# A change to a kernel

A Trainium2 kernel in raw Bass. Each change is traced through the code before it is run; then its result is given, and at the end why.

## The kernel

This version passes the check below. Parts that the changes do not touch are left out, as marked.

~~~python
from contextlib import ExitStack
import numpy as np
import concourse.bass as bass
from concourse import mybir
F32 = mybir.dt.float32
F32R = mybir.dt.float32r
U8 = mybir.dt.uint8
U32 = mybir.dt.uint32
ALU = mybir.AluOpType
ACT = mybir.ActivationFunctionType
AX_X = mybir.AxisListType.X
P = 128
# ... lines 13 to 15 left out
H = 16
HD = D // H
S = 12544
# ... lines 19 to 32 stand in the diff
NJ = S // SC
KT = SC // P
SW = SC // 2
# ... lines 36 to 48 left out
class Steps:
    def __init__(self, sem, names):
        self.sem, self.names, self.at = sem, names.split(), 0
    def done(self, ins, name):
        assert self.names[self.at] == name, (self.names[self.at], name)
        self.at += 1
        ins.then_inc(self.sem, 1)
    def wait(self, eng, name):
        eng.wait_ge(self.sem, self.names.index(name) + 1)
def wait_at(eng, sem, value):
    if isinstance(value, int) and value <= 0:
        return
    eng.wait_ge(sem, value)
# ... lines 62 to 64 left out
    before = n - 1
# ... lines 66 to 79 left out
def pack_columns(parts):
    at, out = 0, {}
    for name, width in parts:
# ... lines 83 to 105 left out
CONST_COLS, N_CONST = pack_columns([
    ("ident", P), ("same_head", P), ("shift_down", P), ("shift_up", P), ("sel_high", 4 * P), ("sel_low", 4 * P),
    ("iota", E), ("pair_rows", 2)])
HIST_COLS, N_HIST = pack_columns([
    ("W", KD * C2), ("W1", CT * P), ("W2", 1), ("b", CT), ("g", CT), ("beta", CT), ("b1", 1), ("b2", 1)])
L0_COLS, N_L0 = pack_columns([
    ("x_q", KD * D), ("x_k", KD * D), ("x_v", KD * D), ("x_proj", KD * D), ("kg1", CT * D), ("kg2", KD * H * 9),
    ("a_kvh", KD * 3 * D), ("a_q", KD * D), ("a_o", KD * D), ("gates", KD * (E + 1)), ("a_bq", KD),
    ("kg_g", D), ("kg_b", D), ("beta", D), ("ln_w", D), ("ln_b", D)])
L0_ROWS, N_ROWS0 = pack_columns([("kg_b1", D), ("kg_b2", H * 9), ("proj_b", D), ("a_kvh", 3 * D), ("a_bo", D)])
# ... lines 116 to 123 stand in the diff
    ("rms", D), ("gn_w", D), ("gn_b", D), ("u1", KD * 64), ("b1", FH // P), ("u2", FH // P * 64)])
L1_ROWS, N_ROWS1 = pack_columns([("b_gated", D), ("b_proj", D), ("b2", D)])
V_COLS, N_V = pack_columns([("v1", FH), ("v2", D)])
TABLE_COLS, N_TABLES = pack_columns([("cos", 2 * D), ("sin", 2 * D), ("decay", H * T)])
def constants():
    out = np.zeros((P, N_CONST), np.float32)
    def put(name, values):
        at, width = CONST_COLS[name]
        out[:, at:at + width] = values
# ... lines 133 to 149 left out
def tables():
    f = np.float32
    half = D // 2
    scale_vec = (np.arange(0, D, 2, dtype=f) + f(0.4 * D)) / f(1.4 * D)
    power = np.arange(-T // 2, T - T // 2, dtype=f) / f(128)
    scale = (scale_vec[None, :] ** power[:, None]).astype(f)
# ... lines 156 to 167 left out
def build_kernel(nc, ctx_t, x_in, mask_in, const_in, hist_in, l0_in, rows0_in, xw_in, x_bo_in, x_o_in, l1_in, rows1_in, v_in,
                 tables_in, out):
    with ExitStack() as outer:
        def sem(name):
            return outer.enter_context(nc.semaphore(name))
        def sb(name, shape, dt=F32, scope=outer):
            return scope.enter_context(nc.sbuf_tensor(name, shape, dt))
        bank = outer.enter_context(nc.psum_tensor("bank", [P, 8, 512], F32))
        const = sb("const", [P, N_CONST])
# ... lines 177 to 181 left out
        half_power = sb("half_power", [P, 2])
# ... lines 183 to 187 left out
        def part(tile, cols, name, k=None):
            at, width = cols[name]
            view = tile[:, at:at + width]
            return view if k is None else view.rearrange("p (k n) -> p k n", k=k)
        ident = part(const, CONST_COLS, "ident")
        same_head = part(const, CONST_COLS, "same_head")
# ... lines 194 to 203 stand in the diff
        w_high = sb("w_high", [P, KD, C2], F32R, scope=la)
        w_low = sb("w_low", [P, KD, C2], F32R, scope=la)
        w_mean = sb("w_mean", [P, KD], scope=la)
# ... lines 207 to 213 stand in the diff
        hc_low = sb("hc_low", [P, 2, KD, CH], F32R, scope=la)
# ... lines 215 to 231 stand in the diff
        keep = sb("keep", [P, T], scope=lb)
        hide = sb("hide", [P, T], scope=lb)
        q_blocks = sb("q_blocks", [P, KD, 8, T], scope=lb)
        kT = sb("kT", [P, KD, T], scope=lb)
        v0 = sb("v0", [P, D], scope=lb)
        att = sb("att", [P, 3, H, T + 2], scope=lb)
        conv = sb("conv", [P, H, T], scope=lb)
        tap_part = sb("tap_part", [P, H - DVE_HEADS, T], scope=lb)
        probT = sb("probT", [P, H, T], scope=lb)
# ... lines 241 to 247 stand in the diff
        kg_n = sb("kg_n", [P, D], scope=lb)
        kg_h = sb("kg_h", [P, D], scope=lb)
        kg_hT = sb("kg_hT", [P, KD, P], scope=lb)
        kern = sb("kern", [P, H, 9], scope=lb)
        kern_m = sb("kern_m", [P, H], scope=lb)
        s_max = sb("s_max", [P, H], scope=lb)
        s_sum = sb("s_sum", [P, H], scope=lb)
        o0 = sb("o0", [P, D], scope=lb)
        oT = sb("oT", [P, KD, T], scope=lb)
# ... lines 257 to 346 left out
        lf.close()
        v_hist = {name: part(hw, HIST_COLS, name) for name in HIST_COLS}
        w_raw = part(hw, HIST_COLS, "W", KD)
# ... lines 350 to 356 stand in the diff
        dve_s = Steps(sem("dve_steps"), DVE_STEPS)
        act_s = Steps(sem("act_steps"), ACT_STEPS)
# ... lines 359 to 369 stand in the diff
        c_max, c_red = sem("c_max"), sem("c_red")
        c_vt, c_val = sem("c_vt"), sem("c_val")
        c_new, c_nt, c_ntc = sem("c_new"), sem("c_nt"), sem("c_ntc")
        c_al, c_alx, c_rs, c_hm = sem("c_al"), sem("c_alx"), sem("c_rs"), sem("c_hm")
        c_a1 = sem("c_a1")
        c_q = [sem("c_q0"), sem("c_q1")]
        c_sc, c_exp = sem("c_sc"), sem("c_exp")
        c_wt, c_ev = sem("c_wt"), sem("c_ev")
        gates_passed = sem("gates_passed")
        c_ot, c_add = sem("c_ot"), sem("c_add")
        block = outer.enter_context(nc.Block())
        @block.sync
        def _(sp):
# ... lines 383 to 402 stand in the diff
            def load_ctx(j):
                wait_at(sp, c_high, j)
                wait_at(sp, c_low, j)
                sp.dma_start(s_raw[:, :, :], hist_src[:, :, bass.ds(j * SC, SC)]).then_inc(c_loaded, 16)
            for j in range(3):
                load_ctx(j)
            with sp.Fori(3, NJ) as j:
                load_ctx(j)
            sp.wait_ge(c_val, KT * NJ)
            sp.wait_ge(c_kl, 4 * NJ)
            for b in range(2):
                for q in range(4):
                    sp.wait_ge(c_stack[b][q], 48 * NJ // 2)
            sp.dma_start(w1[:, :], l1_in).then_inc(ld_l1, 16)
            sp.dma_start(rows1[:, :], rows1_in).then_inc(ld_l1, 16)
            sp.dma_start(v_w[:, :], v_in).then_inc(ld_l1, 16)
            sp.dma_start(x_o[:, :, :], x_o_in.rearrange("(k d) n -> d k n", d=HD)).then_inc(ld_xo, 16)
            sp.wait_ge(c_sc, PAIRS * (NJ - 1))
            sp.dma_start(tab[:, :], tables_in).then_inc(ld_l1, 16)
            dve_s.wait(sp, "x6")
            sp.dma_start(out, x[:, :]).then_inc(stored, 16)
            sp.wait_ge(stored, 16)
        @block.tensor
        def _(pe):
            def product(out_ap, pairs):
                for n, (lhs, rhs) in enumerate(pairs):
                    last = nc.tensor.matmul(out_ap, lhs, rhs, start=(n == 0), stop=(n == len(pairs) - 1))
                return last
            dve_s.wait(pe, "hist_constants")
# ... lines 432 to 440 stand in the diff
                    last = product(bank[:, 2 * b + half, (c % 2) * CH:(c % 2 + 1) * CH],
                                   [(w[:, k, cols], v[:, b, k]) for k in range(KD)
                                    for w, v in ((w_high, hc_high), (w_low, hc_high), (w_high, hc_low))])
                last.then_inc(h_proj, 1)
            def mean_square(n):
# ... lines 446 to 492 stand in the diff
                    last = nc.tensor.transpose(bank[:, at, k * P:(k + 1) * P], src[:, k * P:(k + 1) * P], ident)
                pe_s.done(last, name_out)
            def bias(rows, cols, name, lo=0, width=None):
                at, n = cols[name]
                width = n if width is None else width
                return (ones_row[0:1, :], rows[0:1, at + lo:at + lo + width])
            pe.wait_ge(ld_small, 32)
            pe.wait_ge(ld_l0, 16 * L0_PIECES)
# ... lines 501 to 604 left out
            def contract(r):
# ... lines 606 to 610 left out
                        last = nc.tensor.matmul(bank[:, 6 + n // 2, (n % 2) * D:(n % 2 + 1) * D], hid[:, r % 2, n],
                                                down[:, r * ER + n], start=True, stop=True)
                else:
# ... lines 614 to 619 stand in the diff
                for u in range(2 * r - 2, 2 * r):
                    if r == 1:
                        dve_s.wait(pe, "g_neg")
# ... lines 623 to 625 left out
                    keys_product(u // 4, u // 4, u % 4, at=u % 2)
# ... lines 627 to 631 left out
            pe.wait_ge(ld_xw, 32)
# ... lines 633 to 653 left out
            def turn_maxima(j, b):
                pe.wait_ge(c_new, j + 1)
                nc.tensor.transpose(bank[0:H, 7, 0:T], neg_max[:, b, :].bitcast(F32), ident).then_inc(c_nt, 1)
            def turn_sums(j, half):
                pe.wait_ge(c_ev, NG * j + 4 * half + 4)
# ... lines 659 to 667 left out
            def sums_read(j, half):
                return lambda: pe.wait_ge(c_add, 2 * j + half + 1)
# ... lines 670 to 685 left out
            def weigh(j, b, p):
# ... lines 687 to 689 left out
                for u in (2 * p, 2 * p + 1):
# ... lines 691 to 693 left out
                    for hh in range(2):
                        at = 32 * (2 * hh + k % 2)
# ... lines 696 to 767 left out
            pe.wait_ge(ld_xo, 16)
# ... lines 769 to 824 left out
            pe_s.done(product(bank[:, 5, 0:D], [(qT2[:, :], v2w), bias(rows1, L1_ROWS, "b2")]), "out6")
        @block.scalar
        def _(act):
            own = [0]
            def link(ins):
                own[0] += 1
                ins.then_inc(act_own, 1)
                act.wait_ge(act_own, own[0])
# ... lines 833 to 887 stand in the diff
            own[0] += 1
            act_s.done(A(v0[:, :], bank[:, 3, 0:D], ACT.Copy), "kv0")
            for n, name in ((0, "shift_down"), (1, "shift_up")):
                for b in range(4):
                    pe_s.wait(act, f"{name}{b}")
                    act_s.done(A(att[:, 2 * n, 4 * b:4 * b + 4, 1:T + 1],
                                 bank[:, b, :].rearrange("p (h t) -> p h t", t=T), ACT.Copy),
                               ("down0_", "up0_")[n] + str(b))
            dve_s.wait(act, "g_shift")
# ... lines 897 to 902 left out
            for h in range(H):
                if h == DVE_HEADS:
                    dve_s.wait(act, "s_max_rest")
                ins = A(conv[:, h, :], conv[:, h, :], ACT.Exp, bias=s_max[:, h:h + 1], accum_out=s_sum[:, h:h + 1])
# ... lines 907 to 918 left out
            def keys_high(j, b, n, u, at=7):
# ... lines 920 to 924 left out
                A(k_high[:, b, m, w * SW:(w + 1) * SW], bank[:, at, 0:SW], ACT.Identity,
                  bias=xb[:, m:m + 1]).then_inc(c_kh, 1)
            for r in range(E // ER + 1):
# ... lines 928 to 932 left out
                if r == 1:
                    act.wait_ge(ld_xw, 32)
# ... lines 935 to 937 left out
            def value_copy(j, b, k):
# ... lines 939 to 943 left out
                A(v, bank[:, 7, 0:D].rearrange("p (h c) -> p h c", c=HD), ACT.Copy).then_inc(c_val, 1)
            def exponentials(j, b, p):
                act.wait_ge(c_sc, PAIRS * j + p + 1)
                wait_at(act, c_wt, PAIRS * j + p - NPB + 1)
                A(prob[:, p % NPB, :, :], bank[:, bank_of(EXP_BANKS, p), :].rearrange("p (u t) -> p u t", u=2),
                  ACT.Exp).then_inc(c_exp, 1)
            def sums_copy(j, g):
                act.wait_ge(c_wt, PAIRS * j + (KT * g + KT - 1) // 2 + 1)
                wait_at(act, c_ot, 2 * (j - 1) + g // 4 + 1)
                A(o_part[:, g, :], bank[:, 2 + g % 2, 0:T], ACT.Copy).then_inc(c_ev, 1)
            def rescale(j):
                act.wait_ge(c_al, j + 1)
                wait_at(act, c_rs, j)
                A(alpha[:, :], alpha_log[:, :], ACT.Exp).then_inc(c_alx, 1)
# ... lines 958 to 988 left out
            b1 = part(w1, L1_COLS, "b1")
            for c in range(FH // P):
                ins = A(hT[:, c, :], bank[:, 2 + c // 4, (c % 4) * T:(c % 4 + 1) * T], ACT.Gelu_apprx_tanh,
                        bias=b1[:, c:c + 1])
            act_s.done(ins, "hT")
        @block.gpsimd
        def _(pool):
            TT = nc.gpsimd.tensor_tensor
            nc.gpsimd.memset(half_power[:, 0:1], -0.5).then_inc(pool_own, 1)
            pool_s.done(nc.gpsimd.memset(half_power[:, 1:2], 0.5), "half_power")
            pool.wait_ge(pool_own, 1)
            pool_s.wait(pool, "half_power")
            pool.wait_ge(ld_const, 16)
            def low_part(n, b):
                pool.wait_ge(h_high, n + 1)
# ... lines 1004 to 1027 stand in the diff
                pool_s.done(TT(to, of, half_power[:, which:which + 1].broadcast_to([P, n]), ALU.pow), name_out)
            power("var1", "rstd1", rstd[:, :], var_eps[:, :])
            power("var_kg", "rstd_kg", rstd[:, :], var_eps[:, :])
# ... lines 1031 to 1033 left out
            def link(ins):
                passed[0] += 1
                ins.then_inc(pool_own, 1)
                pool.wait_ge(pool_own, passed[0])
# ... lines 1038 to 1049 left out
            def context_low(j):
                pool.wait_ge(c_high, j + 1)
                TT(s_low[:, :, :], s_raw[:, :, :], s_high[:, :, :].bitcast(F32), ALU.subtract).then_inc(c_low, 1)
            def gate(number):
                wait_at(pool, gates_passed, number)
                TT(gate_cell[:, :], half_power[0:1, 0:1], half_power[0:1, 0:1], ALU.mult).then_inc(gates_passed, 1)
# ... lines 1056 to 1101 left out
        def _(dve):
            V = nc.vector
            own = [0]
            def link(ins):
                own[0] += 1
                ins.then_inc(dve_own, 1)
                dve.wait_ge(dve_own, own[0])
            def done(ins, name):
                dve_s.done(ins, name)
# ... lines 1111 to 1117 stand in the diff
            link(V.tensor_reduce(w_mean[:, :], w_raw, AX_X, ALU.add))
            link(V.tensor_scalar(w_mean[:, :], w_mean[:, :], 1.0 / C2, None, ALU.mult))
            link(V.tensor_tensor(w_centered[:, :, :], w_raw, w_mean[:, :].unsqueeze(2).broadcast_to([P, KD, C2]),
                                 ALU.subtract))
            link(V.tensor_copy(w_high[:, :, :], w_centered[:, :, :]))
            link(V.tensor_tensor(w_low[:, :, :], w_centered[:, :, :], w_high[:, :, :].bitcast(F32), ALU.subtract))
            link(V.tensor_copy(w2_wide[:, :], v_hist["W2"].broadcast_to([P, P])))
# ... lines 1125 to 1207 stand in the diff
                src = x if src is None else src
                link(V.bn_stats(stats6[:, :], src))
                link(V.bn_aggr(mv[:, :], stats6[:, :]))
                done(V.tensor_scalar(var_eps[:, :], mv[:, 1:2], LN_EPS, None, ALU.add), f"var{n}")
                pool_s.wait(dve, f"rstd{n}")
            def norm_turn(n):
                layer_norm(n, x[:, :])
                done(V.tensor_scalar(xn[:, :], x[:, :], mv[:, 0:1], rstd[:, :], ALU.subtract, ALU.mult), f"xn{n}")
# ... lines 1216 to 1219 left out
            dve.wait_ge(ld_small, 32)
# ... lines 1221 to 1229 left out
            def head_blocks(out, b, m, name=None):
                ins = V.tensor_tensor(out[:, m], b.unsqueeze(1).broadcast_to([P, 8, T]),
                                      head_col.unsqueeze(2).broadcast_to([P, 8, T]), ALU.mult)
                link(ins) if name is None else done(ins, name)
            head_blocks(q_blocks, bank[:, 1, 0:T], 0)
            head_blocks(q_blocks, bank[:, 1, T:2 * T], 1, "q_blocks0")
            for b in range(4):
                pe_s.wait(dve, f"scores0_{b}")
                done(V.scalar_tensor_tensor(out=att[:, 1, 4 * b:4 * b + 4, 1:T + 1],
                                            in0=bank[:, 4 + b, :].rearrange("p (h t) -> p h t", t=T), scalar=HD ** -0.5,
# ... lines 1240 to 1254 stand in the diff
            layer_norm("_kg", bank[:, 4, 0:D])
            link(V.tensor_scalar(kg_n[:, :], bank[:, 4, 0:D], mv[:, 0:1], rstd[:, :], ALU.subtract, ALU.mult))
            link(V.tensor_tensor(kg_n[:, :], kg_n[:, :], part(w0, L0_COLS, "kg_g"), ALU.mult))
            done(V.tensor_tensor(kg_n[:, :], kg_n[:, :], part(w0, L0_COLS, "kg_b"), ALU.add), "kg_n")
# ... lines 1259 to 1262 left out
            link(V.tensor_reduce(kern_m[:, :], kp, AX_X, ALU.max))
# ... lines 1264 to 1271 left out
            for tap in range(9):
                for h in range(DVE_HEADS):
                    src = att[:, tap // 3, h, tap % 3:tap % 3 + T]
                    if tap == 0:
                        ins = V.tensor_scalar(conv[:, h, :], src, kern[:, h, 0:1], None, ALU.mult)
                    else:
                        dve.wait_ge(dve_own, own[0] - DVE_HEADS + 1)
                        ins = V.scalar_tensor_tensor(out=conv[:, h, :], in0=src, scalar=kern[:, h, tap:tap + 1],
                                                     in1=conv[:, h, :], op0=ALU.mult, op1=ALU.add)
                    ins.then_inc(dve_own, 1)
                    own[0] += 1
            dve.wait_ge(dve_own, own[0])
# ... lines 1284 to 1304 left out
            dve.wait_ge(ld_xw, 32)
# ... lines 1306 to 1314 left out
            def keys_low(j, b, u, at=7):
                m, w = divmod(u, 2)
                dve.wait_ge(c_kh, 4 * j + u + 1)
                V.scalar_tensor_tensor(out=k_low[:, b, m, w * SW:(w + 1) * SW], in0=bank[:, at, 0:SW],
                                       scalar=xb[:, m:m + 1], in1=k_high[:, b, m, w * SW:(w + 1) * SW].bitcast(F32),
                                       op0=ALU.add, op1=ALU.subtract).then_inc(c_kl, 1)
# ... lines 1321 to 1323 left out
            link(V.tensor_tensor(h_beta[:, :], bank[:, 3, 0:D], part(w0, L0_COLS, "beta"), ALU.add))
# ... lines 1325 to 1366 left out
            def mix(r):
                pe_s.wait(dve, f"contract{r}")
                last = r == E // ER
                for n in range(1 if last else ER):
                    w = s_gate[:, :] if last else score[:, r * ER + n:r * ER + n + 1]
                    ins = V.scalar_tensor_tensor(out=x[:, :], in0=bank[:, 6 + n // 2, (n % 2) * D:(n % 2 + 1) * D],
# ... lines 1373 to 1407 left out
            def reduce_unit(j, v):
# ... lines 1409 to 1412 left out
                V.tensor_reduce(unit_max[:, h, w:w + 1], bank[:, bank_of(MAX_BANKS, v), 0:SW], AX_X, ALU.max, negate=True).then_inc(c_red, 1)
            def new_maxima(j, b, n):
# ... lines 1415 to 1423 left out
                V.tensor_tensor(alpha_log[:, :], neg_max[:, b, :].bitcast(F32), neg_max[:, 1 - b, :].bitcast(F32),
                                ALU.subtract).then_inc(c_al, 1)
# ... lines 1426 to 1434 left out
            def add_sums(j, half):
                dve.wait_ge(c_ot, 2 * j + half + 1)
                dve.wait_ge(c_rs, j + 1)
                wait_at(dve, c_add, 2 * j + half)
                a = acc[:, 4 * half:4 * half + 4]
                parts = bank[:, 7, :].rearrange("p (g q c) -> p g q c", g=4, q=4)
                V.tensor_tensor(a, a, parts[:, :, 0:4:2, 0:VW], ALU.add).then_inc(c_a1, 1)
                dve.wait_ge(c_a1, 2 * j + half + 1)
                V.tensor_tensor(a, a, parts[:, :, 1:4:2, 0:VW], ALU.add).then_inc(c_add, 1)
# ... lines 1444 to 1540 left out
def kernel(**inputs):
# ... lines 1542 to 1552 left out
    X, A, F = "L0_xattn_", "L0_attn_", "L0_ffn_"
# ... lines 1554 to 1557 left out
    l0 = np.concatenate([
        tiles(a[X + "Wq"]), tiles(a[X + "Wk"]), tiles(a[X + "Wv"]), tiles(a[X + "proj_W"]), tiles(a[X + "kg_W1"]),
        tiles(a[X + "kg_W2"]), tiles(kvh), tiles(a[A + "Wq"][:, by_head]), tiles(a[A + "Wo"][by_head, :]),
        tiles(np.concatenate([a[F + "Wg"].T, a[F + "Wsg"].T], 1)), column(a[A + "bq"][by_head]),
        row(a[X + "kg_ln_g"]), row(a[X + "kg_ln_b"]), row(a[A + "beta"][by_head]), row(a[A + "ln_w"][by_head]),
        row(a[A + "ln_b"][by_head])], 1)
    rows0 = np.concatenate([a[X + "kg_b1"], a[X + "kg_b2"], a[X + "proj_b"]]
                           + [a[A + n][by_head] for n in ("bk", "bv", "bh")] + [a[A + "bo"]])[None]
    ffn = np.concatenate([
# ... lines 1567 to 1574 stand in the diff
    xw = np.concatenate([tiles(a[C + "Wq"].T[:, order]), column(a[C + "bq"][order])], 1)
    l1 = np.concatenate([
        tiles(qkvff[:, :3 * D]), tiles(qkvff[:, 3 * D:]), tiles(a[R + "w_gated"].T), tiles(a[R + "w_proj"].T),
        tiles(a[R + "w_ff"].T), row(a[R + "rms_w"]), row(a[R + "gn_w"]), row(a[R + "gn_b"]), tiles(a[L + "U1"]),
        column(a[L + "b1"]), tiles(a[L + "U2"])], 1)
    rows1 = np.concatenate([a[R + "b_gated"], a[R + "b_proj"], a[L + "b2"]])[None]
    arrays = {
        "ctx_t": a["ctx_1024"][0].T, "x": a["x"][0], "mask": a["mask_SxS_bc0"].view(np.uint32), "const": constants(),
        "hist": hist, "l0": l0, "rows0": rows0, "xw": xw, "x_bo": a[C + "bo"][None], "x_o": a[C + "Wo"].T, "l1": l1, "rows1": rows1,
# ... lines 1584 to 1592 left out
~~~

## The check

Each version is built for the chip and then run in the instruction-level simulator with its race detector on. The run must end, and the outputs must be finite and agree with the reference within bounds. A version can fail by a data race, a semaphore race, a deadlock, NaN or inf, wrong values, a read of memory that it has not written, or a refusal by the build. The simulator fills memory that was never written with NaN and refuses most reads of bytes that still belong to an earlier tile.

## Change 1, to the kernel above

~~~diff
--- before.py
+++ after.py
@@ -19,14 +19,18 @@
 LN_EPS = 1e-5
 NEG = -1.0e30
 MIN_START = -3.0e38
-CH = 224
+CH = 256
 NCH = S // CH
-GC = 4
-NGR = NCH // GC
+HB = CH // 2
+PW = 2 * CH
+NP = -(-NCH // 2)
+GC = 8
+GP = GC // 2
+NGR = -(-NCH // GC)
 GW = GC * CH
-HB = CH // 2
 C2 = 512
 CT = C2 // P
+SUM_AT, MAX_COL, N_STAT = 2 * CT, 2 * CT + 1, 2 * CT + 2
 DVE_HEADS = 12
 ROW_TOKENS = D // HD
 SC = 896
@@ -116,8 +120,10 @@
 FFN_COLS, N_FFN = pack_columns([
     ("gate", KD * E * P), ("up", KD * E * P), ("down", E * D), ("s_gate", KD * 4 * P), ("s_up", KD * 4 * P),
     ("s_down", 4 * D)])
-L0_PIECES = NCH - 8
-L0_PIECE = -(-(N_L0 + N_FFN) // L0_PIECES)
+L0_PIECES = 6
+L0_PIECE = -(-N_L0 // L0_PIECES)
+FFN_PIECES = 4
+FFN_PIECE = N_FFN // FFN_PIECES
 XW_COLS, N_XW = pack_columns([("x_w", KD * D), ("x_b", KD)])
 L1_COLS, N_L1 = pack_columns([
     ("qkv", KD * 3 * D), ("ff", KD * 2 * D), ("gated", KD * D), ("proj", KD * D), ("w_ff", CT * D),
@@ -194,10 +200,9 @@
         head_col = same_head.rearrange("p (h d) -> p h d", d=HD)[:, :, 0]
         iota = part(const, CONST_COLS, "iota")
         ab = ExitStack()
-        w_l0 = sb("w_l0", [P, L0_PIECES * L0_PIECE], scope=ab)
-        w0, wf = w_l0[:, 0:N_L0], w_l0[:, N_L0:N_L0 + N_FFN]
+        w0 = sb("w_l0", [P, N_L0], scope=ab)
         rows0 = sb("rows0", [1, N_ROWS0], scope=ab)
-        group_stats = sb("group_stats", [P, NGR, 6], scope=ab)
+        group_stats = sb("group_stats", [P, NGR, N_STAT], scope=ab)
         la = ExitStack()
         hw = sb("hw", [P, N_HIST], scope=la)
         w_centered = sb("w_centered", [P, KD, C2], scope=la)
@@ -207,7 +212,6 @@
         b_mean = sb("b_mean", [P, 1], scope=la)
         b_centered = sb("b_centered", [P, CT], scope=la)
         inv_width = sb("inv_width", [P, P], scope=la)
-        all_ones = sb("all_ones", [P, P], scope=la)
         w2_wide = sb("w2_wide", [P, P], scope=la)
         hc_raw = sb("hc_raw", [P, 2, KD, CH], scope=la)
         hc_high = sb("hc_high", [P, 2, KD, CH], F32R, scope=la)
@@ -215,17 +219,16 @@
         square = sb("square", [P, CT, CH], scope=la)
         square2 = sb("square2", [P, 2, CH], scope=la)
         square1 = sb("square1", [P, CH], scope=la)
-        h_var = sb("h_var", [HB, 2], scope=la)
-        h_rstd = sb("h_rstd", [HB, 2], scope=la)
-        h_diag = sb("h_diag", [HB, 2, HB], scope=la)
+        h_var = sb("h_var", [P, 2], scope=la)
+        h_rstd = sb("h_rstd", [P, 2], scope=la)
         rstd_wide = sb("rstd_wide", [P, CH], scope=la)
-        normed = sb("normed", [P, 2, CT, CH], scope=la)
+        normed = sb("normed", [P, 2, CT, PW], scope=la)
         eh = sb("eh", [P, 2, CT, GW], scope=la)
-        hidden = sb("hidden", [P, CH], scope=la)
+        hidden = sb("hidden", [P, PW], scope=la)
         logits = sb("logits", [P, 2, GW], scope=la)
-        weight = sb("weight", [P, 2, GW], scope=la)
-        stat = sb("stat", [P, 2, 6], scope=la)
+        pair_max = sb("pair_max", [P, 2, GP], scope=la)
         la.close()
+        wf = sb("w_ffn", [P, N_FFN], scope=ab)
         lb = ExitStack()
         mask_bytes = sb("mask_bytes", [P, T // 4], U32, scope=lb)
         masked = sb("masked", [P, T], scope=lb)
@@ -241,7 +244,7 @@
         g_max = sb("g_max", [P, 1], scope=lb)
         g_w = sb("g_w", [P, NGR], scope=lb)
         g_sum = sb("g_sum", [P, NGR], scope=lb)
-        g_cc = sb("g_cc", [P, NGR, CT], scope=lb)
+        g_cc = sb("g_cc", [P, NGR, 2 * CT], scope=lb)
         g_one = sb("g_one", [P, 1], scope=lb)
         cc = sb("cc", [P, CT], scope=lb)
         cc_wide = sb("cc_wide", [P, CT, P], scope=lb)
@@ -350,7 +353,7 @@
         w1_hist = part(hw, HIST_COLS, "W1", CT)
         ld_const, ld_hist, ld_small = sem("ld_const"), sem("ld_hist"), sem("ld_small")
         ld_l0, ld_mask, ld_l1 = sem("ld_l0"), sem("ld_mask"), sem("ld_l1")
-        ld_xw, ld_xo = sem("ld_xw"), sem("ld_xo")
+        ld_xw, ld_xo, ld_ffn = sem("ld_xw"), sem("ld_xo"), sem("ld_ffn")
         stored = sem("stored")
         dve_own, act_own, pool_own = sem("dve_own"), sem("act_own"), sem("pool_own")
         pe_s = Steps(sem("pe_steps"), PE_STEPS)
@@ -359,11 +362,19 @@
         pool_s = Steps(sem("pool_steps"), POOL_STEPS)
         h_loaded = [sem("h_loaded0"), sem("h_loaded1")]
         h_high, h_low, h_proj, h_sq = sem("h_high"), sem("h_low"), sem("h_proj"), sem("h_sq")
-        h_add2, h_add1, h_ms, h_ve, h_rs, h_dg = (sem("h_add2"), sem("h_add1"), sem("h_ms"), sem("h_ve"), sem("h_rs"),
-                                                  sem("h_dg"))
+        h_add2, h_add1, h_ms, h_ve, h_rs = sem("h_add2"), sem("h_add1"), sem("h_ms"), sem("h_ve"), sem("h_rs")
         h_bc, h_rw, h_nm, h_eh = sem("h_bc"), sem("h_rw"), sem("h_nm"), sem("h_eh")
         h_w1, h_hid, h_w2, h_lg = sem("h_w1"), sem("h_hid"), sem("h_w2"), sem("h_lg")
-        h_gm, h_p, h_ws, h_st = sem("h_gm"), sem("h_p"), sem("h_ws"), sem("h_st")
+        h_gm, h_p, h_ws = sem("h_gm"), sem("h_p"), sem("h_ws")
+        def pair_width(i):
+            return min(PW, S - i * PW)
+        def pairs_of(group):
+            return range(GP * group, min(GP * group + GP, NP))
+        def pieces_of(group):
+            width = min(GW, S - group * GW)
+            return [(half, c, min(GW // 2, width - half * GW // 2)) for half in range(-(-width // (GW // 2)))
+                    for c in range(CT)]
+        PIECES = sum(len(pieces_of(g)) for g in range(NGR))
         c_loaded, c_high, c_low = sem("c_loaded"), sem("c_high"), sem("c_low")
         c_proj, c_kh, c_kl = sem("c_proj"), sem("c_kh"), sem("c_kl")
         c_stack = [[sem(f"c_stack{b}{q}") for q in range(4)] for b in range(2)]
@@ -383,20 +394,24 @@
             sp.dma_start(const[:, :], const_in).then_inc(ld_const, 16)
             sp.dma_start(hw[:, :], hist_in).then_inc(ld_hist, 16)
             hist_src = ctx_t.rearrange("(k p) s -> p k s", p=P)
-            def load_chunk(n, b):
+            def load_chunk(n):
                 wait_at(sp, h_low, n - 1)
-                sp.dma_start(hc_raw[:, b], hist_src[:, :, bass.ds(n * CH, CH)]).then_inc(h_loaded[b], 16)
-            for n in range(8):
-                load_chunk(n, n % 2)
-            sp.dma_start(x[:, :], x_in).then_inc(ld_small, 16)
-            sp.dma_start(rows0[:, :], rows0_in).then_inc(ld_small, 16)
-            with sp.Fori(0, NCH // 8 - 1) as i:
-                for r in range(8):
-                    load_chunk(8 * i + (8 + r), r % 2)
-                    piece = bass.ds((8 * i + r) * L0_PIECE, L0_PIECE)
-                    sp.dma_start(w_l0[:, piece], l0_in[:, piece]).then_inc(ld_l0, 16)
+                sp.dma_start(hc_raw[:, n % 2], hist_src[:, :, n * CH:(n + 1) * CH]).then_inc(h_loaded[n % 2], 16)
+            for n in range(NCH):
+                load_chunk(n)
+                if n == 7:
+                    sp.dma_start(x[:, :], x_in).then_inc(ld_small, 16)
+                    sp.dma_start(rows0[:, :], rows0_in).then_inc(ld_small, 16)
+                if n % 6 == 5 and n // 6 - 1 in range(L0_PIECES):
+                    lo = (n // 6 - 1) * L0_PIECE
+                    hi = min(lo + L0_PIECE, N_L0)
+                    sp.dma_start(w0[:, lo:hi], l0_in[:, lo:hi]).then_inc(ld_l0, 16)
             dve_s.wait(sp, "history_done")
             sp.dma_start(mask_bytes[:, :], mask_in).then_inc(ld_mask, 16)
+            for n in range(FFN_PIECES):
+                lo = n * FFN_PIECE
+                sp.dma_start(wf[:, lo:lo + FFN_PIECE],
+                             l0_in[:, N_L0 + lo:N_L0 + lo + FFN_PIECE]).then_inc(ld_ffn, 16)
             dve_s.wait(sp, "x1")
             sp.dma_start(x_wts[:, :], xw_in).then_inc(ld_xw, 16)
             sp.dma_start(x_bo[:, :], x_bo_in).then_inc(ld_xw, 16)
@@ -432,9 +447,10 @@
             pe.wait_ge(ld_hist, 16)
             pe_s.done(product(bank[:, 4, 0:CT], [(inv_width[:, :], v_hist["b"])]), "bias_mean")
             dve_s.wait(pe, "hist_weights")
-            def project(n, b, half):
+            def project(n, half):
+                b = n % 2
                 if half == 0:
-                    wait_at(pe, h_low, n + 1)
+                    pe.wait_ge(h_low, n + 1)
                 wait_at(pe, h_nm, CT * (n - 2) + 2 * half + 2)
                 for c in (2 * half, 2 * half + 1):
                     cols = slice(c * P, (c + 1) * P)
@@ -446,47 +462,45 @@
                 pe.wait_ge(h_add1, n + 1)
                 wait_at(pe, h_ve, n)
                 for s in range(2):
-                    last = nc.tensor.matmul(bank[0:HB, 4, s:s + 1], square1[:, s * HB:(s + 1) * HB],
+                    last = nc.tensor.matmul(bank[:, 7, s:s + 1], square1[:, s * HB:(s + 1) * HB],
                                             inv_width[:, 0:1], start=True, stop=True)
                 last.then_inc(h_ms, 1)
             def spread_rstd(n):
-                pe.wait_ge(h_dg, n + 1)
+                pe.wait_ge(h_rs, n + 1)
                 wait_at(pe, h_rw, n)
                 for s in range(2):
-                    last = nc.tensor.matmul(bank[:, 5, s * HB:(s + 1) * HB], all_ones[0:HB, :], h_diag[:, s, :],
-                                            start=True, stop=True)
+                    last = nc.tensor.matmul(bank[:, 4, s * HB:(s + 1) * HB], h_rstd[:, s:s + 1].broadcast_to([P, P]),
+                                            ident, start=True, stop=True)
                 last.then_inc(h_bc, 1)
-            def weight_hidden(n, gb, k):
-                pe.wait_ge(h_eh, CT * n + CT)
-                wait_at(pe, h_hid, n)
-                product(bank[:, 6, 0:CH], [(w1_hist[:, c, :], eh[:, gb, c, k * CH:(k + 1) * CH])
-                                           for c in range(CT)]).then_inc(h_w1, 1)
-            def weight_logit(n):
-                pe.wait_ge(h_hid, n + 1)
-                wait_at(pe, h_lg, n)
-                nc.tensor.matmul(bank[:, 7, 0:CH], w2_wide[:, :], hidden[:, :], start=True, stop=True).then_inc(h_w2, 1)
-            def history_slot(n, s, last=NCH - 1):
-                def here(lag):
-                    return not isinstance(n, int) or 0 <= n - lag <= last
-                if here(0):
-                    project(n, s % 2, 0)
-                if here(1):
+            def weight_hidden(i, part_of):
+                gb, at, width = i // GP % 2, i % GP * PW, pair_width(i)
+                pe.wait_ge(h_eh, CT * i + 2 * part_of + 2)
+                if part_of == 0:
+                    wait_at(pe, h_hid, i)
+                for c in (2 * part_of, 2 * part_of + 1):
+                    last = nc.tensor.matmul(bank[:, 5, 0:width], w1_hist[:, c, :], eh[:, gb, c, at:at + width],
+                                            start=(c == 0), stop=(c == CT - 1))
+                if part_of == 1:
+                    last.then_inc(h_w1, 1)
+            def weight_logit(i):
+                width = pair_width(i)
+                pe.wait_ge(h_hid, i + 1)
+                wait_at(pe, h_lg, i)
+                nc.tensor.matmul(bank[:, 6, 0:width], w2_wide[:, :], hidden[:, 0:width],
+                                 start=True, stop=True).then_inc(h_w2, 1)
+            for n in range(NCH + 6):
+                if n < NCH:
+                    project(n, 0)
+                if 1 <= n <= NCH:
                     mean_square(n - 1)
-                if here(0):
-                    project(n, s % 2, 1)
-                if here(3):
-                    weight_logit(n - 3)
-                if here(1):
+                if n < NCH:
+                    project(n, 1)
+                if 1 <= n <= NCH:
                     spread_rstd(n - 1)
-                if here(2):
-                    weight_hidden(n - 2, (s - 2) % 8 // GC, (s - 2) % GC)
-            for n in range(8):
-                history_slot(n, n)
-            with pe.Fori(0, NCH // 8 - 1) as i:
-                for r in range(8):
-                    history_slot(8 * i + (8 + r), r)
-            for n in range(NCH, NCH + 4):
-                history_slot(n, n % 8)
+                if n % 2 == 0 and 0 <= n // 2 - 3 < NP:
+                    weight_logit(n // 2 - 3)
+                if 0 <= n // 2 - 2 < NP:
+                    weight_hidden(n // 2 - 2, n % 2)
             def turn(name_in, src, name_out, at=0, banks=None):
                 dve_s.wait(pe, name_in)
                 for k in range(KD):
@@ -614,6 +628,7 @@
                     last = product(bank[:, 6, 0:D], [(hid[:, r % 2, n], sdown[:, n]) for n in range(4)])
                 pe_s.done(last, f"contract{r}")
             ROUNDS = E // ER + 1
+            pe.wait_ge(ld_ffn, 16 * FFN_PIECES)
             expand(0)
             for r in range(1, ROUNDS):
                 expand(r)
@@ -833,55 +848,55 @@
             A = nc.scalar.activation
             act.wait_ge(ld_hist, 16)
             dve_s.wait(act, "hist_weights")
-            def hide_act(n):
-                act.wait_ge(h_w1, n + 1)
-                wait_at(act, h_w2, n)
-                A(hidden[:, :], bank[:, 6, 0:CH], ACT.Gelu, bias=v_hist["b1"]).then_inc(h_hid, 1)
-            def features(n, gb, k, group):
-                for c in range(CT):
-                    if k == 0:
-                        wait_at(act, h_ws, CT * (group - 2) + c + 1)
-                    act.wait_ge(h_nm, CT * n + c + 1)
-                    A(eh[:, gb, c, k * CH:(k + 1) * CH], normed[:, k % 2, c, :], ACT.Gelu,
-                      bias=v_hist["beta"][:, c:c + 1], scale=v_hist["g"][:, c:c + 1]).then_inc(h_eh, 1)
-            def squares(n, b):
-                wait_at(act, h_add2, n)
-                for c in range(CT):
-                    if c % 2 == 0:
-                        act.wait_ge(h_proj, 2 * n + c // 2 + 1)
-                    ins = A(square[:, c, :], bank[:, 2 * b + c // 2, (c % 2) * CH:(c % 2 + 1) * CH], ACT.Square,
+            def hide_act(i):
+                width = pair_width(i)
+                act.wait_ge(h_w1, i + 1)
+                wait_at(act, h_w2, i)
+                A(hidden[:, 0:width], bank[:, 5, 0:width], ACT.Gelu, bias=v_hist["b1"]).then_inc(h_hid, 1)
+            def features(i, c):
+                group, at, width = i // GP, i % GP * PW, pair_width(i)
+                if at % (GW // 2) == 0:
+                    wait_at(act, h_ws, 2 * CT * (group - 2) + CT * (at // (GW // 2)) + c + 1)
+                act.wait_ge(h_nm, CT * min(2 * i + 1, NCH - 1) + c + 1)
+                A(eh[:, group % 2, c, at:at + width], normed[:, i % 2, c, 0:width], ACT.Gelu,
+                  bias=v_hist["beta"][:, c:c + 1], scale=v_hist["g"][:, c:c + 1]).then_inc(h_eh, 1)
+            def squares(n, half):
+                act.wait_ge(h_proj, 2 * n + half + 1)
+                if half == 0:
+                    wait_at(act, h_add2, n)
+                for c in (2 * half, 2 * half + 1):
+                    ins = A(square[:, c, :], bank[:, 2 * (n % 2) + half, (c % 2) * CH:(c % 2 + 1) * CH], ACT.Square,
                             bias=b_centered[:, c:c + 1])
                 ins.then_inc(h_sq, 1)
             def widen(n):
                 act.wait_ge(h_bc, n + 1)
                 wait_at(act, h_nm, CT * n)
-                A(rstd_wide[:, :], bank[:, 5, 0:CH], ACT.Copy).then_inc(h_rw, 1)
-            def weights(group, gb):
+                A(rstd_wide[:, :], bank[:, 4, 0:CH], ACT.Copy).then_inc(h_rw, 1)
+            def weights(group):
+                gb, width = group % 2, min(GW, S - group * GW)
                 act.wait_ge(h_gm, group + 1)
-                wait_at(act, h_ws, CT * (group - 1))
-                wait_at(act, h_st, group - 1)
-                A(weight[:, gb, :], logits[:, gb, :], ACT.Exp, bias=stat[:, gb, 5:6],
-                  accum_out=stat[:, gb, 4:5]).then_inc(h_p, 1)
-            def history_slot(n, s, group, last=NCH - 1):
-                def here(lag):
-                    return not isinstance(n, int) or 0 <= n - lag <= last
-                if here(3):
-                    hide_act(n - 3)
-                if here(2):
-                    features(n - 2, (s - 2) % 8 // GC, (s - 2) % GC, group(s - 2))
-                if s % GC == 3 and here(7):
-                    weights(group(s - 7), (s - 7) % 8 // GC)
-                if here(0):
-                    squares(n, s % 2)
-                if here(1):
+                A(logits[:, gb, 0:width], logits[:, gb, 0:width], ACT.Exp,
+                  bias=group_stats[:, group, MAX_COL:MAX_COL + 1],
+                  accum_out=group_stats[:, group, SUM_AT:SUM_AT + 1]).then_inc(h_p, 1)
+            for n in range(NCH + 7):
+                i, second = n // 2 - 1, n % 2 == 0
+                if second:
+                    i -= 1
+                if n % 2 == 0 and 0 <= n // 2 - 3 < NP:
+                    hide_act(n // 2 - 3)
+                if 0 <= i < NP:
+                    features(i, 2 * second)
+                if n < NCH:
+                    squares(n, 0)
+                if 0 <= i < NP:
+                    features(i, 2 * second + 1)
+                if 1 <= n <= NCH:
                     widen(n - 1)
-            for n in range(8):
-                history_slot(n, n, lambda s: s // GC)
-            with act.Fori(0, NCH // 8 - 1) as i:
-                for r in range(8):
-                    history_slot(8 * i + (8 + r), r, lambda s: 2 * i + (2 + s // GC))
-            for n in range(NCH, NCH + 5):
-                history_slot(n, n % 8, lambda s: NCH // GC + s // GC)
+                if n < NCH:
+                    squares(n, 1)
+                if n % GC == 6 and n // GC >= 1 and n // GC - 1 < NGR - 1:
+                    weights(n // GC - 1)
+            weights(NGR - 1)
             pe_s.wait(act, "qkv0")
             dve_s.wait(act, "history_done")
             A(kT[:, :, :], bank[:, 2, 0:D].rearrange("p (m t) -> p m t", m=KD), ACT.Copy).then_inc(act_own, 1)
@@ -1004,24 +1019,13 @@
                 TT(hc_low[:, b], hc_raw[:, b], hc_high[:, b].bitcast(F32), ALU.subtract).then_inc(h_low, 1)
             def deviation(n):
                 pool.wait_ge(h_ve, n + 1)
-                TT(h_rstd[:, :], h_var[:, :], half_power[0:HB, 0:1].broadcast_to([HB, 2]), ALU.pow).then_inc(h_rs, 1)
-                pool.wait_ge(h_rs, n + 1)
                 wait_at(pool, h_bc, n)
-                TT(h_diag[:, :, :], const[0:HB, 0:HB].unsqueeze(1).broadcast_to([HB, 2, HB]),
-                   h_rstd[:, :].unsqueeze(2).broadcast_to([HB, 2, HB]), ALU.mult).then_inc(h_dg, 1)
-            def history_slot(m, s, last=NCH - 1):
-                if not isinstance(m, int) or 0 <= m - 2 <= last:
-                    wait_at(pool, h_dg, m - 2)
+                TT(h_rstd[:, :], h_var[:, :], half_power[:, 0:1].broadcast_to([P, 2]), ALU.pow).then_inc(h_rs, 1)
+            for m in range(NCH + 2):
+                if 0 <= m - 2:
                     deviation(m - 2)
-                if not isinstance(m, int) or m <= last:
-                    low_part(m, s % 2)
-            for m in range(8):
-                history_slot(m, m)
-            with pool.Fori(0, NCH // 8 - 1) as i:
-                for r in range(8):
-                    history_slot(8 * i + (8 + r), r)
-            for m in range(NCH, NCH + 2):
-                history_slot(m, m % 8)
+                if m < NCH:
+                    low_part(m, m % 2)
             def power(name_in, name_out, to, of, which=0):
                 dve_s.wait(pool, name_in)
                 n = of.shape[1]
@@ -1111,7 +1115,7 @@
                 dve_s.wait(dve, name)
             V.memset(ones_row[:, :], 1.0).then_inc(dve_own, 1)
             V.memset(ones[:, :], 1.0).then_inc(dve_own, 1)
-            V.memset(all_ones[:, :], 1.0).then_inc(dve_own, 1)
+            V.memset(group_stats[:, :, :], 0.0).then_inc(dve_own, 1)
             own[0] += 3
             done(V.memset(inv_width[:, :], 1.0 / C2), "hist_constants")
             dve.wait_ge(ld_hist, 16)
@@ -1125,83 +1129,71 @@
             pe_s.wait(dve, "bias_mean")
             link(V.tensor_reduce(b_mean[:, :], bank[:, 4, 0:CT], AX_X, ALU.add))
             done(V.tensor_scalar(b_centered[:, :], v_hist["b"], b_mean[:, :], None, ALU.subtract), "hist_weights")
-            def high_part(m, b):
-                dve.wait_ge(h_loaded[b], h_round(m))
-                wait_at(dve, h_proj, 2 * (m - 1))
-                V.tensor_copy(hc_high[:, b], hc_raw[:, b]).then_inc(h_high, 1)
-            def h_round(m):
-                return 16 * (m // 2 + 1)
+            def high_part(n):
+                dve.wait_ge(h_loaded[n % 2], 16 * (n // 2 + 1))
+                wait_at(dve, h_proj, 2 * (n - 1))
+                V.tensor_copy(hc_high[:, n % 2], hc_raw[:, n % 2]).then_inc(h_high, 1)
             def variance(n):
                 dve.wait_ge(h_ms, n + 1)
                 wait_at(dve, h_rs, n)
-                V.tensor_scalar(h_var[:, :], bank[0:HB, 4, 0:2], LN_EPS, None, ALU.add).then_inc(h_ve, 1)
+                V.tensor_scalar(h_var[:, :], bank[:, 7, 0:2], LN_EPS, None, ALU.add).then_inc(h_ve, 1)
             def add_squares(n):
-                dve.wait_ge(h_sq, n + 1)
+                dve.wait_ge(h_sq, 2 * n + 2)
                 wait_at(dve, h_add1, n)
                 V.tensor_tensor(square2[:, :, :], square[:, 0:2, :], square[:, 2:4, :], ALU.add).then_inc(h_add2, 1)
                 dve.wait_ge(h_add2, n + 1)
                 wait_at(dve, h_ms, n)
                 V.tensor_tensor(square1[:, :], square2[:, 0, :], square2[:, 1, :], ALU.add).then_inc(h_add1, 1)
-            def normalise(n, b, half):
+            def normalise(n, half):
+                b, at = n % 2, n % 2 * CH
                 dve.wait_ge(h_rw, n + 1)
                 for c in (2 * half, 2 * half + 1):
-                    wait_at(dve, h_eh, CT * (n - 2) + c + 1)
-                    V.scalar_tensor_tensor(out=normed[:, b, c, :],
+                    wait_at(dve, h_eh, CT * (n // 2 - 2) + c + 1)
+                    V.scalar_tensor_tensor(out=normed[:, n // 2 % 2, c, at:at + CH],
                                            in0=bank[:, 2 * b + half, (c % 2) * CH:(c % 2 + 1) * CH],
                                            scalar=b_centered[:, c:c + 1], in1=rstd_wide[:, :],
                                            op0=ALU.add, op1=ALU.mult).then_inc(h_nm, 1)
-            def logit(n, gb, k, group):
-                dve.wait_ge(h_w2, n + 1)
-                if k == 0:
-                    wait_at(dve, h_p, group - 1)
+            def logit(i):
+                group, at, width = i // GP, i % GP * PW, pair_width(i)
+                gb = group % 2
+                dve.wait_ge(h_w2, i + 1)
+                if i % GP == 0:
+                    wait_at(dve, h_ws, 2 * CT * (group - 1))
                     wait_at(dve, h_gm, group - 1)
-                V.tensor_scalar(logits[:, gb, k * CH:(k + 1) * CH], bank[:, 7, 0:CH], v_hist["b2"], None,
-                                ALU.add).then_inc(h_lg, 1)
-                if k == GC - 1:
-                    dve.wait_ge(h_lg, n + 1)
-                    wait_at(dve, h_st, group - 1)
-                    V.tensor_reduce(stat[:, gb, 5:6], logits[:, gb, :], AX_X, ALU.max, negate=True).then_inc(h_gm, 1)
-            def weighted_sum(group, gb, c):
+                V.tensor_scalar(logits[:, gb, at:at + width], bank[:, 6, 0:width], v_hist["b2"], None, ALU.add,
+                                ALU.max, accum_out=pair_max[:, gb, i % GP:i % GP + 1]).then_inc(h_lg, 1)
+                if i == pairs_of(group)[-1]:
+                    dve.wait_ge(h_lg, i + 1)
+                    V.tensor_reduce(group_stats[:, group, MAX_COL:MAX_COL + 1], pair_max[:, gb, 0:i % GP + 1], AX_X,
+                                    ALU.max, negate=True).then_inc(h_gm, 1)
+            def weighted_sum(group, half, c, width):
+                gb, lo = group % 2, half * GW // 2
                 dve.wait_ge(h_p, group + 1)
-                wait_at(dve, h_st, group - 1)
-                V.tensor_tensor_reduce(eh[:, gb, c, :], eh[:, gb, c, :], weight[:, gb, :], 1.0, 0.0, ALU.mult, ALU.add,
-                                       stat[:, gb, c:c + 1]).then_inc(h_ws, 1)
-            def store_stats(group, gb):
-                dve.wait_ge(h_ws, CT * group + CT)
-                V.tensor_copy(group_stats[:, bass.ds(group, 1), :], stat[:, gb:gb + 1, :]).then_inc(h_st, 1)
-            def history_slot(m, s, group, last=NCH - 1):
-                def here(lag, hi=last):
-                    return not isinstance(m, int) or 0 <= m - lag <= hi
-                if here(2):
-                    variance(m - 2)
-                if here(0):
-                    high_part(m, s % 2)
-                for lag, cs in ((9, (0, 1)), (10, (2, 3))):
-                    if (s - lag) % GC == 0 and here(lag):
-                        for c in cs:
-                            weighted_sum(group(s - lag), (s - lag) % 8 // GC, c)
-                if (s - 12) % GC == 0 and here(12):
-                    store_stats(group(s - 12), (s - 12) % 8 // GC)
-                if here(4):
-                    logit(m - 4, (s - 4) % 8 // GC, (s - 4) % GC, group(s - 4))
-                if here(2):
-                    normalise(m - 2, s % 2, 0)
-                if here(1):
-                    add_squares(m - 1)
-                if here(2):
-                    normalise(m - 2, s % 2, 1)
-            for m in range(16):
-                history_slot(m, m % 8, lambda s: m // 8 * 2 + s // GC)
-            loop_round = [None]
-            with dve.Fori(0, NCH // 8 - 2) as i:
-                def h_round(m):
-                    return 64 * i + loop_round[0]
-                for r in range(8):
-                    loop_round[0] = 16 * ((16 + r) // 2 + 1)
-                    history_slot(8 * i + (16 + r), r, lambda s: 2 * i + (4 + s // GC))
-            for m in range(NCH, NCH + 9):
-                history_slot(m, m - NCH, lambda s: NCH // GC + s // GC)
-            dve.wait_ge(h_st, NGR)
+                part_of = eh[:, gb, c, lo:lo + width]
+                V.tensor_tensor_reduce(part_of, part_of, logits[:, gb, lo:lo + width], 1.0, 0.0, ALU.mult, ALU.add,
+                                       group_stats[:, group, half * CT + c:half * CT + c + 1]).then_inc(h_ws, 1)
+            high_part(0)
+            for n in range(NCH + 7):
+                if n + 1 < NCH:
+                    high_part(n + 1)
+                if n % 2 == 1 and 0 <= n // 2 - 3 < NP:
+                    logit(n // 2 - 3)
+                group, piece = divmod(n - 2 * GC + 1, GC)
+                if 0 <= group:
+                    weighted_sum(group, *pieces_of(group)[piece])
+                if 0 <= n - 1 < NCH:
+                    normalise(n - 1, 0)
+                if n < NCH:
+                    add_squares(n)
+                if 0 <= n - 1 < NCH:
+                    normalise(n - 1, 1)
+                if n < NCH:
+                    variance(n)
+            for at in range(NCH + 7 - 2 * GC + 1, GC * NGR):
+                group, piece = divmod(at, GC)
+                if piece < len(pieces_of(group)):
+                    weighted_sum(group, *pieces_of(group)[piece])
+            dve.wait_ge(h_ws, PIECES)
             dve.wait_ge(pe_s.sem, 1)
             done(V.memset(g_one[:, :], 0.0), "history_done")
             def layer_norm(n, src=None):
@@ -1240,15 +1232,15 @@
                                             in1=keep[:, :].unsqueeze(1).broadcast_to([P, 4, T]),
                                             op0=ALU.mult, op1=ALU.mult), f"att0_{b}")
             gs = group_stats
-            link(V.tensor_reduce(g_max[:, :], gs[:, :, 5], AX_X, ALU.min))
-            done(V.tensor_scalar(g_w[:, :], gs[:, :, 5], g_max[:, :], -1.0, ALU.subtract, ALU.mult), "g_shift")
+            link(V.tensor_reduce(g_max[:, :], gs[:, :, MAX_COL], AX_X, ALU.min))
+            done(V.tensor_scalar(g_w[:, :], gs[:, :, MAX_COL], g_max[:, :], -1.0, ALU.subtract, ALU.mult), "g_shift")
             act_s.wait(dve, "g_w")
-            link(V.tensor_tensor(g_sum[:, :], g_w[:, :], gs[:, :, 4], ALU.mult))
+            link(V.tensor_tensor(g_sum[:, :], g_w[:, :], gs[:, :, SUM_AT], ALU.mult))
             link(V.tensor_reduce(g_one[:, :], g_sum[:, :], AX_X, ALU.add))
             link(V.reciprocal(g_one[:, :], g_one[:, :]))
-            link(V.tensor_tensor(g_cc[:, :, :], gs[:, :, 0:CT], g_w[:, :].unsqueeze(2).broadcast_to([P, NGR, CT]),
+            link(V.tensor_tensor(g_cc[:, :, :], gs[:, :, 0:2 * CT], g_w[:, :].unsqueeze(2).broadcast_to([P, NGR, 2 * CT]),
                                  ALU.mult))
-            link(V.tensor_reduce(cc[:, :], g_cc[:, :, :].rearrange("p g c -> p c g"), AX_X, ALU.add))
+            link(V.tensor_reduce(cc[:, :], g_cc[:, :, :].rearrange("p g (h c) -> p c (g h)", c=CT), AX_X, ALU.add))
             link(V.tensor_scalar(cc[:, :], cc[:, :], g_one[:, :], None, ALU.mult))
             done(V.tensor_copy(cc_wide[:, :, :], cc[:, :].unsqueeze(2).broadcast_to([P, CT, P])), "cc_wide")
             pe_s.wait(dve, "kg1")
@@ -1567,8 +1559,7 @@
         tiles(a[F + "We_gate"].reshape(E * P, D).T), tiles(a[F + "We_up"].reshape(E * P, D).T),
         a[F + "We_down"].transpose(2, 0, 1).reshape(P, E * D), tiles(a[F + "Ws_gate"].T), tiles(a[F + "Ws_up"].T),
         tiles(a[F + "Ws_down"].T)], 1)
-    spare = np.zeros((P, L0_PIECES * L0_PIECE - N_L0 - N_FFN), np.float32)
-    l0 = np.concatenate([l0, ffn, spare], 1)
+    l0 = np.concatenate([l0, ffn], 1)
     C, R, L = "L1_xattn_", "L1_attn_", "L1_ffn_"
     order = head_columns()
     qkvff = a[R + "w_qkvff"].T
~~~

### Trace

1. The diff, in order.
- Constants: CH=256, so NCH=49. PW=512, NP=25, GC=8, GP=4, GW=2048, NGR=7, and a 10-column `group_stats`.
- Pieces: six for L0, four for FFN.
- SBUF: `w_l0` splits into `w0` and `wf`, and `wf` is allocated after `la.close()`. `all_ones`, `h_diag`, `weight` and `stat` go, and `pair_max` arrives.
- Semaphores: `ld_ffn` is new; `h_dg` and `h_st` go.
- SP: unrolled loads and FFN pieces.
- PE: variance in bank 7, rstd spread in bank 4, hidden in bank 5, logit in bank 6.
- ACT, Pool, DVE: unrolled slots, pair-wide features, in-place Exp.
- Final reduction over 7x8 columns; host `spare` gone.

2. Shapes. 49*256 = 12544 = S. Pair 24 has width 12544-12288 = 256. Group 6 has width 256, so `pieces_of(6)` gives four pieces and PIECES = 6*8+4 = 52. Banks 2b+half hold 2*256 = 512 fp32, exactly one bank. Hidden and logit outputs are at most 512 columns.

3. Loads. Chunk n waits `h_low >= n-1`, so `low_part(n-2)` has finished. That call waited for `h_high`, which followed the same parity's `h_loaded`. Only one chunk DMA is in flight per `h_loaded` semaphore, as the Trainium skill's DMA page advises. L0 pieces fall at n = 11, 17, 23, 29, 35, 41: six, so the wait for 96 is met. `hi` clips at N_L0.

4. Does `wf` overwrite live history tiles? Its DMAs follow `dve_s.wait(sp, "history_done")`. DVE reaches that after `h_ws >= 52`. This implies the last `h_p`, then the last `h_gm`, `h_w2`, `h_hid`, `h_w1` and `h_eh`, so PE and ACT have finished with the la tiles. Pool's reads are covered by the last `h_bc` behind `h_rw`. PE waits `ld_ffn` 64 before `expand(0)`. N_FFN is made of multiples of 128, so the four pieces cover it. The printed lines show no earlier reader.

5. Space. Tiles in la now: eh 64 KiB, normed 16, logits 16, hc tiles 12, weights near 19, squares and small tiles near 10, about 137 KiB. With w0 near 29 and rows0 near 7 that is about 173 KiB. The full outer total cannot be formed because lines are left out. ab's final extent barely changes, since wf still belongs to it.

6. Variance chain. `mean_square(n)` writes 128 partitions of bank 7, columns 0:2, after `h_add1 n+1` and `h_ve n`. DVE reads after `h_ms n+1`, with `h_rs n` protecting `h_var`. Pool's `deviation(n)` waits `h_ve n+1` and `h_bc n`, so `h_rstd` is free. `spread_rstd` waits `h_rs n+1` and `h_rw n`. Bank 4 also held `bias_mean`, but DVE read it before "hist_weights", for which PE waits.

7. Is the broadcast stationary correct? lhsT[k,m] = rstd[k] and rhs = ident, so out[m,n] = rstd[n], token s*128+n. That matches `square1`'s slice used as lhsT. Both operands are fp32 SBUF with K=M=128. The dim-0 partition step stays ordinary; only the free step is zero. `ident` is ordered: Pool waits `ld_const` before `low_part`, and PE waits `h_low`.

8. Projection reuse. `project(n, half)` waits `h_nm >= 4(n-2)+2*half+2`, exactly the normalised half of that bank. `squares(n-2)` lies behind it through h_sq, h_add1, h_ms and h_rw. `squares(n,half)` waits `h_proj 2n+half+1`; `add_squares` waits `h_sq 2n+2`. `square` is freed by `h_add2 n`.

9. Features. `features(i,c)` waits for the second chunk's c, or chunk 48 when i=24. `normalise(n)` waits `h_eh 4(n//2-2)+c+1`, the reader of the same normed slot and c. For eh, pair 8 (group 2, at 0) waits `h_ws c+1`: piece (group 0, half 0, c). Pair 10 at 1024 waits `4+c+1`: half 1. Pairs at 512 and 1536 fall inside those halves. This closes.

10. Hidden accumulation. `weight_hidden` opens c=0 in one slot and closes c=3 in the next. Could another start=True in bank 5 clear its bits? Interleaved matmuls go to banks 2, 3, 4 and 7. The Trainium skill's PSUM page limits a first-matmul clear to one bank and its written quadrants, so the partial sum survives.

11. Slots, for deadlock. DVE slot n runs high_part(n+1), normalise(n-1), add_squares(n), variance(n). Variance(n) needs PE slot n+1's mean_square(n), behind project(n+1,0). That needs high_part(n+1) and normalise(n-1,0), both earlier in DVE slot n, plus low_part(n+1). Pool's previous item deviation(n-1) needs variance(n-1), already issued. ACT widen(n-1) in slot n needs PE spread(n-1), whose rstd comes from variance(n-1). Squares(n,1) follows it. No cycle.

12. Slower streams. Pair i: features at ACT 2i+3 and 2i+4; hidden matmuls at PE 2i+4 and 2i+5; hide_act at ACT 2i+6; logit matmul at PE 2i+6; DVE logit at 2i+7. Group g: last logit at 8g+13, Exp at ACT 8g+14, first sum at DVE 8g+15. Logit for pair 4g at slot 8g+7 waits h_ws 8(g-1), whose last piece ran at slot 8g+6. Features of group g, half h need pieces from DVE slots 8g-1+4h+c, earlier than their own slots. This closes too.

13. The end. PE slots stop at 54: weight_logit(24). ACT weights run at 14 through 54 for groups 0-5, then weights(6). DVE slot 55 runs logit(24), waiting h_ws 40; groups 0-4 give 40 by slot 54. Slot 55 then does group 5, piece 0. The tail covers at = 41..55: seven pieces of group 5 and four of group 6. Total 52, equal to the wait.

14. Logit and Exp. `tensor_scalar` adds b2 and uses ALU.max for `accum_out` into one column of `pair_max`. The Trainium skill does not give the accumulator's seed; any finite shift at least as large as the maximum, including one floored at zero, cancels in the later group weighting unless it is extreme. The reduce waits `h_lg i+1`. In-place Exp reads logits after h_gm; sums read them after h_p. The logits buffer is reused only after all sums of group g-2.

15. Unwritten statistics. Group 6 never writes columns 4-7; is that a NaN? `V.memset(group_stats[:, :, :], 0.0)` writes them first, counted in `own[0] += 3` and waited for by later links. ACT's accumulation follows h_gm, so the memset is ordered.

16. Final reduction. g_cc is contiguous 7x8. In `(g h)`, the g step 8 equals two h steps of 4, so it merges to 14 at step 4. Adding both halves per c gives four totals, and the denominator uses one sum per group.

17. Weighing. No ordering gap, count mismatch or shape fault was found. Residual doubt lies in hidden space totals and the accumulator form. The riskiest new access is the `wf` DMA over former history tiles; `dve_s.wait(sp, "history_done")`, behind `dve.wait_ge(h_ws, PIECES)`, closes it. The forecast is a pass.

Verdict before the run: it passes the check (chance of passing: 83 in 100).

### Result

The version passed the check. It also gave the right result on a Trainium2 chip.

## Why change 1 passed

A near version deadlocked:

~~~text
DeadlockException: Deadlock detected!
simulate(): machine quiescent with 15 timeline(s) still parked — deadlock:
  Core 0: PE waits for ACT, ACT waits for DVE, DVE waits for PE.
  The program has branches, so an instruction said to be still to come may never run.
  Core 0: PE is stuck at I-2165 (Matmult, kernel.py:481): h_eh (Sem131) is 98 and must be >= 100. ACT I-6185 (Activation, kernel.py:861) would add 1, but comes 1 instruction after I-6184, where ACT is stuck; 1 more instruction would add to it.
[cut]
~~~

From that version to this one:

~~~diff
--- before.py
+++ after.py
@@ -1180,5 +1180,5 @@
                     logit(n // 2 - 3)
                 group, piece = divmod(n - 2 * GC + 1, GC)
-                if 0 <= group and n < NCH:
+                if 0 <= group:
                     weighted_sum(group, *pieces_of(group)[piece])
                 if 0 <= n - 1 < NCH:
@@ -1190,5 +1190,5 @@
                 if n < NCH:
                     variance(n)
-            for at in range(NCH - 2 * GC + 1, GC * NGR):
+            for at in range(NCH + 7 - 2 * GC + 1, GC * NGR):
                 group, piece = divmod(at, GC)
                 if piece < len(pieces_of(group)):
~~~

The riskiest place is the drain, where ACT, DVE and PE wait on each other for the last pair.

ACT's `features(24, 2)` has group 6, at 0, so `wait_at(act, h_ws, ...)` needs 2\*4\*4 + 2 + 1 = 35. Here the `if 0 <= group:` line lets DVE issue piece 34 (group 4, piece 2) in slot 49, making `h_ws` 35. `logit(24)`, which waits for PE's `h_w2` at 25, comes only in slot 55. Piece 34 needs `h_p` 5. Its Exp is in ACT slot 46, fed by `logit(19)` in DVE slot 45, so nothing points forward.

The near version had `if 0 <= group and n < NCH:`. Its loop sums ended at slot 48 with piece 33, so `h_ws` stopped at 34; piece 34 sat in the tail behind `logit(24)`. The message fits: PE's `weight_hidden(24, 1)` needs `h_eh` 4\*24 + 4 = 100 and sees 98, with `features(24, 2)` and `features(24, 3)` missing. The DVE instruction is cut from the message, but is likely `logit(24)`.

The tail start `NCH + 7 - 2 * GC + 1` = 41 continues after slot 55's piece 40, so each piece is issued once and `h_ws` reaches 52.

The rule comes from code and message: on an in-order stream, an increment must not stand behind a wait that depends on it.

The trace in hindsight. The forecast was right. Steps 12 and 13 decided it. They placed the group g-2 sums at DVE slots 8g-1+4h+c, ahead of the features that need them, and counted 40 sums before slot 55 and 52 in all. For g=6, h=0, c=2 the formula gives slot 49, the very sum the near version postponed; the trace did not single it out.

Step 5's space figures rested on left-out sizes, `E` and `D` among them, and step 14 left the accumulator's seed open. The result settles that the build fits and that the max accumulation gives acceptable values in the simulator and on the chip for the tested inputs. It does not reveal the seed.

To carry over. When a software pipeline is unrolled with lagged stages, run the drain slots by hand. For each engine, check that the increments another engine still needs are issued before the first wait that depends on those increments, and that the tail resumes exactly where the loop stopped.
